# A change to a kernel

A Trainium2 kernel in raw Bass. Each change is traced through the code before it is run; then its result is given, and at the end why.

## The inputs

From the reference program:

~~~python
kernel_name = 'mk_seq_postln_d1_jaxref_r4_69a562'
_drawn_inputs = setup_inputs
def setup_inputs(seed: int=0):
    np.random.seed(seed)
    _w = jnp.asarray
    def _L0_attn_setup():
        import jax, jax.numpy as jnp
        import numpy as np
        B, L, D = (2, 512, 256)
        H, HD = (16, 64)
        LD = 64
        key = jax.random.key(seed)
        ks = jax.random.split(key, 6)
        s = lambda fan_in: 1.0 / np.sqrt(fan_in)
        x_bld = jax.random.normal(ks[0], (B, L, D), dtype=jnp.float32)
        Wq = jax.random.normal(ks[1], (D, H, HD), dtype=jnp.float32) * s(D)
        Wkv_down = jax.random.normal(ks[2], (D, LD), dtype=jnp.float32) * s(D)
        Wk_up = jax.random.normal(ks[3], (LD, H, HD), dtype=jnp.float32) * s(LD)
        Wv_up = jax.random.normal(ks[4], (LD, H, HD), dtype=jnp.float32) * s(LD)
        Wout = jax.random.normal(ks[5], (H, HD, D), dtype=jnp.float32) * s(H * HD)
        return {'x_bld': x_bld, 'Wq': Wq, 'Wkv_down': Wkv_down, 'Wk_up': Wk_up, 'Wv_up': Wv_up, 'Wout': Wout}
    _L0_attn_in = _L0_attn_setup()
    def _L0_ffn_setup():
        import math
        import jax, jax.numpy as jnp
        import numpy as np
        CAPACITY_FACTOR = 1.25
        key = jax.random.key(seed)
        ks = jax.random.split(key, 5)
        B, S, H, F, E = (4, 1024, 256, 256, 32)
        scale_in = 1.0 / math.sqrt(H)
        scale_mid = 1.0 / math.sqrt(F)
        return {'x': jax.random.normal(ks[0], (B, S, H), dtype=jnp.float32), 'w_router': jax.random.normal(ks[1], (H, E), dtype=jnp.float32) * scale_in, 'w_gate': jax.random.normal(ks[2], (E, H, F), dtype=jnp.float32) * scale_in, 'w_up': jax.random.normal(ks[3], (E, H, F), dtype=jnp.float32) * scale_in, 'w_down': jax.random.normal(ks[4], (E, F, H), dtype=jnp.float32) * scale_mid}
    _L0_ffn_in = _L0_ffn_setup()
    _d = {'L0_attn_x_bld': _L0_attn_in['x_bld'], 'L0_attn_Wq': _L0_attn_in['Wq'], 'L0_attn_Wkv_down': _L0_attn_in['Wkv_down'], 'L0_attn_Wk_up': _L0_attn_in['Wk_up'], 'L0_attn_Wv_up': _L0_attn_in['Wv_up'], 'L0_attn_Wout': _L0_attn_in['Wout'], 'L0_ffn_w_router': _L0_ffn_in['w_router'], 'L0_ffn_w_gate': _L0_ffn_in['w_gate'], 'L0_ffn_w_up': _L0_ffn_in['w_up'], 'L0_ffn_w_down': _L0_ffn_in['w_down']}
    _x0 = _d['L0_attn_x_bld']
    _d['L0_attn_x_bld'] = jax.random.normal(jax.random.fold_in(jax.random.key(seed), 1), (8, 1024, 256), dtype=_x0.dtype)
    del _x0
    return _d
def setup_inputs(seed=0):
    import zlib
    import numpy as np
    out = dict(_drawn_inputs(seed))
    spreads = {}
    factors = {}
    for name, (base, spread) in spreads.items():
        noise = np.random.default_rng([zlib.crc32(name.encode()), seed]).standard_normal(out[name].shape)
        drawn = base * np.exp(spread * noise) if base else spread * noise
        out[name] = jnp.asarray(drawn.astype(out[name].dtype))
    for name, factor in factors.items():
        out[name] = (out[name] * factor).astype(out[name].dtype)
    return out
~~~

## The kernel

This version passes the check below. Parts that the changes do not touch are left out, as marked.

~~~python
import math
from contextlib import ExitStack
import numpy as np
import concourse.bass as bass
from concourse import mybir
ALU = mybir.AluOpType
ACT = mybir.ActivationFunctionType
AX = mybir.AxisListType
F32 = mybir.dt.float32
F32R = mybir.dt.float32r
BF16 = mybir.dt.bfloat16
I32 = mybir.dt.int32
P = 128
BANK = 512
# ... lines 15 to 17 left out
def build_layer(nc, x, Wq, Wkv, Wk_up, Wv_up, Wout, w_router, w_gate, w_up, w_down, out):
    B, L, D = x.shape
    _, H, HD = Wq.shape
    LD = Wkv.shape[1]
    E, _, F = w_gate.shape
    T = B * L
    C = int(math.ceil(1.25 * T / E))
    NT = L // P
    NPAIR = H // 2
    KD = D // P
    KF = F // P
    HPB = BANK // P
    assert HD == 64 and LD == 64 and KD == 2 and KF == 2 and NT == 8 and D == 256 and C <= BANK
    SLOTS = E * C
    W = D + 2
    GATE, TOKEN = D, D + 1
    BLOCKS = [(r, min(P, C - r)) for r in range(0, C, P)]
    NB = len(BLOCKS)
    AHEAD = 8
    assert E % AHEAD == 0
    PAIRS = B * NPAIR
    NSLOT = 12
    SLOT = [(0, j) for j in range(HPB)] + [(1, j) for j in range(NT)]
    first_query = lambda t: P * max(0, SLOT[t][1] - HPB * SLOT[t][0])
    on_diagonal = lambda t: SLOT[t][1] >= HPB * SLOT[t][0]
    UNITS = ([(h, i, 0) for i in range(HPB) for h in range(2)]
             + [(h, i, k) for i in range(HPB, NT) for k in range(2) for h in range(2)])
    NU = len(UNITS)
    UNITS_AT = [range(2 * t, 2 * t + 2) for t in range(NSLOT)]
    assert NU == 2 * NSLOT
    kept_by = lambda n: n // NSLOT * NT + sum(on_diagonal(t) for t in range(n % NSLOT + 1))
    NPROBS = 6
    NHEADS = NPAIR + 1
    NADD = 11
    ADDS_OF = [2, 2, 3, 4, 5, 5, 6, 7, 8, 9, 10, 11]
    slots_x = nc.dram_tensor("slots_x", [SLOTS, W], F32, kind="Internal").ap()
# ... lines 54 to 56 left out
    with ExitStack() as ctx:
        def sb(name, shape, dt=F32, stack=ctx):
            return stack.enter_context(nc.sbuf_tensor(name, shape, dt))
        def sem(name):
            return ctx.enter_context(nc.semaphore(name))
        turned_ps = [ctx.enter_context(nc.psum_tensor(f"turned_ps{i}", [P, 2, BANK], F32)) for i in range(2)]
        row_ps = [ctx.enter_context(nc.psum_tensor(f"row_ps{i}", [P, BANK], F32)) for i in range(2)]
        value_ps = ctx.enter_context(nc.psum_tensor("value_ps", [P, BANK], F32))
        misc_ps = ctx.enter_context(nc.psum_tensor("misc_ps", [P, BANK], F32))
        ident = sb("ident", [P, P])
        stat6 = sb("stat6", [P, 16, 6])
        mean_var = sb("mean_var", [P, 16, 2])
        var_eps = sb("var_eps", [P, 16])
# ... lines 70 to 75 stand in the diff
        ones_bf = sb("ones_bf", [P, P], BF16, attn)
# ... lines 77 to 90 stand in the diff
        probs = sb("probs", [P, NPROBS, 2, BANK], F32, attn)
        sums = [sb(f"sums{c}", [P, 2, BANK], F32, attn) for c in range(2)]
        unit_max = sb("unit_max", [P, NT, 2], F32, attn)
        neg_max = [sb(f"neg_max{c}", [P, NT], F32, attn) for c in range(2)]
        max_rows = [sb(f"max_rows{c}", [NT, P], F32R, attn) for c in range(2)]
# ... lines 96 to 98 left out
        headsT = sb("headsT", [P, NHEADS, L], F32, attn)
        x1 = sb("x1", [P, NT, W], F32, attn)
        x1T = sb("x1T", [P, KD, L], F32, attn)
        lat_full = x1T[0:LD, 0, :]
# ... lines 103 to 105 left out
        wkv2 = sb("wkv2", [P, KD, 2 * LD], F32, attn)
        wkv_hi = sb("wkv_hi", [P, KD, 2 * LD], F32R, attn)
        wkv_lo = sb("wkv_lo", [P, KD, 2 * LD], F32R, attn)
        wr = sb("wr", [P, KD, E], F32, attn)
        logit = sb("logit", [P, NT, E], F32, attn)
        work_a = sb("work_a", [P, NT, E], F32, attn)
        work_b = sb("work_b", [P, NT, E], F32, attn)
        onehot = sb("onehot", [P, NT, E], BF16, attn)
        earlier = sb("earlier", [P, NT, E], BF16, attn)
# ... lines 115 to 120 stand in the diff
            at[0] += cols
            return room[:, at[0] - cols:at[0]]
        wq_in = carve(KD * H * HD).rearrange("p (k n) -> p k n", k=KD)
        wqT = carve(NPAIR * D)
        wk_in = carve(H * HD)
        wv_in = carve(H * HD)
        wkT = carve(NPAIR * LD)
        wvT = carve(NPAIR * LD)
        wout_in = x1[:, :, 0:D]
        ZR = 2
# ... lines 131 to 138 stand in the diff
        ex_y = sb("ex_y", [P, 4, NB, D], F32, tail)
        neg_mean = sb("neg_mean", [P, 4 * NB], F32, tail)
        shift = sb("shift", [P, 4 * NB], F32, tail)
        tail.close()
        const_ready = sem("const_ready")
        w_loaded = sem("w_loaded")
        zeroed = sem("zeroed")
        first_full = sem("first_full")
# ... lines 147 to 152 stand in the diff
        xT_hi_done = sem("xT_hi_done")
        lat_hi_done = sem("lat_hi_done")
        lat_full_done = sem("lat_full_done")
        q_hi_done = sem("q_hi_done")
        rows_full = sem("rows_full")
        max_done = sem("max_done")
# ... lines 159 to 168 left out
        normalised = sem("normalised")
# ... lines 170 to 175 left out
        alone_ready = sem("alone_ready")
        alone_stored = sem("alone_stored")
# ... lines 178 to 183 left out
        ex_loaded = [sem(f"ex_loaded{i}") for i in range(AHEAD)]
# ... lines 185 to 193 left out
        ex_sent = [sem(f"ex_sent{i}") for i in range(4)]
        FIRST_USES = ([("wqT", c) for c in range(4)] + [("wkT", 0), ("wvT", 0)]
# ... lines 196 to 199 left out
        FIRST = {u: i for i, u in enumerate(FIRST_USES)}
        first_bank = lambda n: turned_ps[n // 2 % 2][:, n % 2, :]
        EARLY, LATE = {}, {}
        for gp in range(PAIRS):
            b, p = divmod(gp, NPAIR)
            late = {t: [] for t in range(NSLOT)}
            late[0].append(("maxT", gp, 1))
            if gp + 1 < PAIRS:
                late[1].append(("q", gp + 1, 1))
                EARLY[gp, 4] = [("maxT", gp + 1, 0)]
            if gp:
                late[3].append(("sums", gp - 1, 1))
            late[6].append(("sums", gp, 0))
            if gp + 2 < PAIRS:
                late[9 if p == NPAIR - 2 else 8].append(("q", gp + 2, 0))
            if b and p == 0:
                for i in range(NT):
                    late[4 + i].append(("proj", b - 1, i))
            if b and p == 1:
                for t, use in zip((2, 5, 7, 9), [("x1T", b - 1, hf, kd) for hf in range(2) for kd in range(KD)]):
                    late[t].append(use)
                late[11].append(("logits", b - 1))
            if b and p == 2:
                late[7].append(("pos", b - 1))
            if b + 1 < B and p == NPAIR - 2:
                for t, c in zip((2, 5, 7, 8), (0, 2, 1, 3)):
                    late[t].append(("xT", b + 1, c))
                late[10].append(("lat", b + 1, 0))
                late[11].append(("lat", b + 1, 1))
            if b + 1 < B and p == NPAIR - 1:
                late[5].append(("keys", b + 1))
# ... lines 231 to 256 stand in the diff
            return (e * NB + n) % 2, (e * NB + n) // 2
        ex_ring = [row_ps[0], row_ps[1], value_ps, misc_ps]
        NCONST = 17
        block = ctx.enter_context(nc.Block())
        @block.sync
        def _(sp):
            sp.dma_start(wq_in, Wq.rearrange("(k p) h e -> p k (h e)", p=P)).then_inc(w_loaded, 16)
            sp.dma_start(wk_in[0:LD, :], Wk_up.rearrange("c h e -> c (h e)")).then_inc(w_loaded, 16)
            sp.dma_start(wv_in[0:LD, :], Wv_up.rearrange("c h e -> c (h e)")).then_inc(w_loaded, 16)
            sp.dma_start(wout_in, Wout.rearrange("(j h) e o -> (h e) j o", h=2)).then_inc(w_loaded, 16)
            sp.dma_start(wkv2[:, :, 0:LD], Wkv.rearrange("(k p) c -> p k c", p=P)).then_inc(w_loaded, 16)
            sp.dma_start(wkv2[:, :, LD:], Wkv.rearrange("(k p) c -> p k c", p=P)).then_inc(w_loaded, 16)
            sp.dma_start(wr[:, :, :], w_router.rearrange("(k p) e -> p k e", p=P)).then_inc(w_loaded, 16)
            for b in range(2):
                sp.dma_start(x_in[b][:, :, :], x_tiles[b]).then_inc(x_loaded[b], 16)
            sp.wait_ge(const_ready, 2)
            zero_view = slots_x.rearrange("(n r p) w -> n p r w", r=ZR, p=P)
            for n in range(zero_view.shape[0]):
                sp.dma_start(zero_view[n], zero_rows).then_inc(zeroed, 16)
            def load_q_max(gp, c):
                cols = slice(c * BANK, (c + 1) * BANK)
                sp.wait_ge(q_hi_done, 2 * gp + c + 1)
                for h in range(2):
                    sp.dma_start(q_max[0:LD, c, h, :].bitcast(F32), q_hl[gp % 2][h * LD:(h + 1) * LD, h, cols].bitcast(F32)
                                 ).then_inc(q_max_loaded[c], 16)
                wait_emptied(sp, ("maxT", gp, c))
                sp.dma_start(q_max[LD:LD + 1, c, :, :].rearrange("p h q -> p (h q)").bitcast(F32),
                             max_rows[c][:, :].bitcast(F32)).then_inc(q_max_loaded[c], 16)
            load_q_max(0, 0)
            for gp in range(PAIRS):
                b, p = divmod(gp, NPAIR)
                if gp:
                    sp.wait_ge(turned_full, NSLOT * gp)
                load_q_max(gp, 1)
                if gp + 1 < PAIRS:
                    sp.wait_ge(turned_full, NSLOT * gp + HPB)
                    load_q_max(gp + 1, 0)
                if b and p == 2:
                    sp.wait_ge(alone_ready, b)
                    sp.dma_start(out_tiles[b - 1], x_in[(b - 1) % 2][:, :, :]).then_inc(alone_stored, 16)
# ... lines 297 to 319 stand in the diff
        def _(pool):
            nc.gpsimd.memset(zero_rows[:, :, 0:TOKEN], 0.0).then_inc(const_ready, 1)
            nc.gpsimd.memset(zero_rows[:, :, TOKEN:W].bitcast(I32), int(FAR)).then_inc(const_ready, 1)
            nc.gpsimd.memset(mean_var[:, :, :], 0.0).then_inc(const_ready, 1)
            nc.gpsimd.iota(token_i[:, :], [[P, NT]], base=0, channel_multiplier=1).then_inc(const_ready, 1)
# ... lines 325 to 331 left out
            nc.gpsimd.iota(expert_i[:, :], [[1, E]], base=-E, channel_multiplier=0).then_inc(const_ready, 1)
# ... lines 333 to 355 left out
            def add_probs(gp, t):
# ... lines 357 to 363 left out
                if c == 0 and j == 0:
                    if gp:
                        pool.wait_ge(misc_full, MISC["sums", gp - 1, 0] + 1)
                    nc.gpsimd.tensor_copy(sums[0][:, :, 0:P], now[:, :, 0:P]).then_inc(added, 1)
                elif j == 1:
                    if c == 1 and gp:
                        pool.wait_ge(misc_full, MISC["sums", gp - 1, 1] + 1)
# ... lines 371 to 377 left out
            def divide(gp, c):
# ... lines 379 to 381 left out
                nc.gpsimd.tensor_tensor(dst, dst, rinv_rows[c][:, :], ALU.mult).then_inc(normalised, 1)
# ... lines 383 to 399 left out
            def send(b, i):
                pool.wait_ge(send_ready, b + 1)
                nc.gpsimd.indirect_dma_start(
                    out=slots_x, out_offset=bass.IndirectOffsetOnAxis(ap=send_idx[:, i:i + 1], axis=0),
                    in_=x1[:, i, :], in_offset=None, bounds_check=SLOTS - 1, oob_is_err=False).then_inc(sent, 16)
# ... lines 405 to 421 left out
            for i in range(NT):
                send(LAST, i)
            pool.wait_ge(sent, 16 * NT * B)
            pool.wait_ge(alone_stored, 16 * B)
            def root(e):
                part = slice(e % 4 * NB, (e % 4 + 1) * NB)
# ... lines 428 to 433 left out
            def send_back(e):
                pool.wait_ge(ex_o_ready, e + 1)
                for n, (r0, nr) in enumerate(BLOCKS):
                    nc.gpsimd.indirect_dma_start(
                        out=out_rows, out_offset=bass.IndirectOffsetOnAxis(
                            ap=ex_x[0:nr, e % AHEAD, n, TOKEN:W].bitcast(I32), axis=0),
                        in_=ex_y[0:nr, e % 4, n, :], in_offset=None, bounds_check=T - 1, oob_is_err=False
                        ).then_inc(ex_sent[e % 4], 16)
            for e in range(0, E, 2):
# ... lines 443 to 446 left out
            for u in range(2):
                send_back(E - 2 + u)
        @block.tensor
        def _(pe):
            def take(use):
                if use in FIRST:
                    n = FIRST[use]
# ... lines 454 to 464 stand in the diff
                bank = take(("wqT", c))
                for k in range(4):
                    j, kd = 2 * c + k // 2, k % 2
                    mm = nc.tensor.transpose(bank[:, k * P:(k + 1) * P], wq_in[:, kd, j * P:(j + 1) * P], ident[:, :])
                mm.then_inc(first_full, 1)
            for name, w in (("wkT", wk_in), ("wvT", wv_in)):
                bank = take((name, 0))
                for j in range(NPAIR):
                    mm = nc.tensor.transpose(bank[:, j * LD:(j + 1) * LD], w[0:LD, j * P:(j + 1) * P], ident[0:LD, 0:LD])
                mm.then_inc(first_full, 1)
# ... lines 475 to 478 left out
            for h in range(2):
                rows = slice(h * HD, (h + 1) * HD)
                for kd in range(KD):
                    bank = take(("A", h, kd))
                    for j in range(NPAIR):
                        mm = nc.tensor.matmul(bank[:, j * LD:(j + 1) * LD],
                                              wqT[rows, j * D + kd * P:j * D + (kd + 1) * P],
                                              wkT[rows, j * LD:(j + 1) * LD], start=True, stop=True)
                    mm.then_inc(first_full, 1)
            for h in range(2):
                rows = slice(h * HD, (h + 1) * HD)
                for c in range(4):
                    bank = take(("V", h, c))
                    for j in (2 * c, 2 * c + 1):
                        mm = nc.tensor.matmul(bank[rows, (j % 2) * D:(j % 2 + 1) * D], wvT[rows, j * LD:(j + 1) * LD],
                                              wout_in[rows, j, :], start=True, stop=True)
                    mm.then_inc(first_full, 1)
# ... lines 496 to 501 left out
            def turn_x(b, c):
# ... lines 503 to 509 left out
                mm.then_inc(full_of(use), 1)
            def make_latents(b, hf):
# ... lines 512 to 515 left out
                product(bank, wkv_hi, wkv_lo, hf).then_inc(full_of(use), 1)
            def turn_latents(b):
# ... lines 518 to 522 left out
                mm.then_inc(full_of(use), 1)
            def project_q(gp, hf):
# ... lines 525 to 531 left out
                product(bank, fold_hi[:, :, w], fold_lo[:, :, w], hf).then_inc(full_of(use), 1)
            def row_scores(gp, u):
# ... lines 534 to 536 left out
                if u in (0, 2 * HPB):
                    wait_emptied(pe, ("q", gp, u // (2 * HPB)))
                    if gp % NPAIR == 0:
                        wait_emptied(pe, ("lat", b, u // (2 * HPB)))
                if n >= 2:
                    pe.wait_ge(max_done, n - 1)
# ... lines 543 to 546 left out
            def turn_max(gp, c):
                use = ("maxT", gp, c)
                bank = take(use)
                if c == 0:
                    pe.wait_ge(max_done, gp * NU + 2 * HPB)
                else:
                    pe.wait_ge(max_combined, gp + 1)
                nc.tensor.transpose(bank[0:NT, 0:P], neg_max[c][:, :], ident[:, :]).then_inc(misc_full, 1)
# ... lines 555 to 570 left out
            def values(n0):
                for n in (n0, n0 + 1):
                    gp, t = divmod(n, NSLOT)
                    c, j = SLOT[t]
                    b = gp // NPAIR
                    if j == 0:
                        if 2 * gp + c:
                            pe.wait_ge(value_free, 2 * gp + c)
                        if gp % NPAIR == 0 and c == 0:
# ... lines 580 to 585 left out
                    for h in range(2):
                        mm = nc.tensor.matmul(value_ps[h * LD:(h + 1) * LD, q0:BANK], lat_keys[b % 2][:, j, :],
                                              probs[:, n % NPROBS, h, q0:BANK], start=(j == 0),
                                              stop=(j == HPB * (c + 1) - 1))
                mm.then_inc(values_done, 1)
            def total(gp, c):
                use = ("sums", gp, c)
                bank = take(use)
                pe.wait_ge(added, gp * NADD + (HPB if c == 0 else NADD))
                for h in range(2):
                    mm = nc.tensor.matmul(bank[h * LD:(h + 1) * LD, :], ones_f[:, :], sums[c][:, h, :], start=True, stop=True)
# ... lines 597 to 608 stand in the diff
                pe.wait_ge(x1_ready, b * 2 + hf + 1)
                for k in range(HPB):
                    mm = nc.tensor.transpose(bank[:, k * P:(k + 1) * P], x1[:, hf * HPB + k, kd * P:(kd + 1) * P], ident[:, :])
                mm.then_inc(full_of(use), 1)
            def route(b):
                use = ("logits", b)
                bank = take(use)
                for i in range(NT):
                    for kd in range(KD):
                        mm = nc.tensor.matmul(bank[:, i * E:(i + 1) * E], x1T[:, kd, i * P:(i + 1) * P],
                                              wr[:, kd, :], start=(kd == 0), stop=(kd == KD - 1))
                mm.then_inc(full_of(use), 1)
            def count(b):
                use = ("pos", b)
                bank = take(use)
                pe.wait_ge(onehot_ready, b + 1)
                nc.tensor.matmul(bank[:, 0:NT * E], before_bf[:, :], onehot[:, :, :].rearrange("p t e -> p (t e)"),
                                 start=True, stop=False)
                for d in range(1, NT):
                    nc.tensor.matmul(bank[:, d * E:NT * E], ones_bf[:, :],
                                     onehot[:, 0:NT - d, :].rearrange("p t e -> p (t e)"), start=False, stop=False)
# ... lines 630 to 636 stand in the diff
            for hf in range(2):
                make_latents(0, hf)
            for gp, hf in ((0, 0), (0, 1), (1, 0)):
                project_q(gp, hf)
            turn_latents(0)
            for u in range(NU):
# ... lines 643 to 646 left out
            for gp in range(PAIRS):
                for t in range(NSLOT):
# ... lines 649 to 651 left out
                    if gp + 1 < PAIRS:
# ... lines 653 to 656 left out
                    for use in LATE[gp, t]:
                        STAGES[use[0]](*use[1:])
            values(PAIRS * NSLOT - 2)
            for use in ENDING:
                if use[0] == "logits":
                    for kd in range(KD):
# ... lines 663 to 669 stand in the diff
                if e:
                    pe.wait_ge(ex_t_ready, e)
                for kd in range(KD):
                    for n, (r0, nr) in enumerate(BLOCKS):
                        mm = nc.tensor.transpose(ex_ring[kd][:, r0:r0 + nr], ex_x[0:nr, k, n, kd * P:(kd + 1) * P],
                                                 ident[0:nr, 0:nr])
                mm.then_inc(ex_t_full, 1)
            def gate_and_up(e):
                pe.wait_ge(ex_t_ready, e + 1)
                for f in range(KF):
                    if e:
                        pe.wait_ge(ex_h_ready[f], e)
                    for m in range(2):
                        for kd in range(KD):
                            mm = nc.tensor.matmul(turned_ps[f][:, m, 0:C],
                                                  ex_w[e % AHEAD][:, m, kd, f * P:(f + 1) * P], ex_xT[:, e % 4, kd, :],
                                                  start=(kd == 0), stop=(kd == KD - 1))
                    mm.then_inc(ex_g_full, 1)
            def down(e):
                for f in range(KF):
                    pe.wait_ge(ex_h_ready[f], e + 1)
                for n, (r0, nr) in enumerate(BLOCKS):
# ... lines 692 to 694 left out
                    for f in range(KF):
                        mm = nc.tensor.matmul(ex_ring[2 + bank][0:nr, 0:D], ex_h[:, e % 4, f, r0:r0 + nr],
                                              ex_w[e % AHEAD][:, 2, f, :], start=(f == 0), stop=(f == KF - 1))
# ... lines 698 to 700 left out
            for e in range(0, E, 2):
# ... lines 702 to 708 left out
        def _(act):
            for name, dst in (("wkT", wkT), ("wvT", wvT)):
                use = (name, 0)
                bank = wait_full(act, use)
                nc.scalar.copy(dst, bank).then_inc(free_of(use), 1)
# ... lines 714 to 719 left out
            for h in range(2):
                rows = slice(h * HD, (h + 1) * HD)
                for c in range(4):
                    use = ("V", h, c)
                    bank = wait_full(act, use)
                    nc.scalar.copy(fold_v[rows, 2 * c:2 * c + 2, :].rearrange("p j n -> p (j n)"), bank[rows, :]
                                   ).then_inc(free_of(use), 1)
            def high_x(b, c):
                bank = wait_full(act, ("xT", b, c))
                nc.scalar.copy(xT_hi[:, c // 2, (c % 2) * BANK:(c % 2 + 1) * BANK], bank).then_inc(xT_hi_done, 1)
# ... lines 730 to 739 left out
            def copy_x1T(b, hf, kd):
                use = ("x1T", b, hf, kd)
                bank = wait_full(act, use)
                nc.scalar.copy(x1T[:, kd, hf * BANK:(hf + 1) * BANK], bank).then_inc(free_of(use), 1)
# ... lines 744 to 754 left out
            def copy_heads(gp, c):
                if gp >= NHEADS and gp % NPAIR == 1 and c == 0:
                    act.wait_ge(misc_full, MISC["proj", gp // NPAIR - 1, NT - 1] + 1)
                last = gp * NSLOT + (HPB - 1 if c == 0 else NSLOT - 1)
                act.wait_ge(values_done, last // 2 + 1)
                nc.scalar.copy(headsT[:, gp % NHEADS, c * BANK:(c + 1) * BANK], value_ps[:, :]).then_inc(value_free, 1)
            def pass_alone(b, i):
                act.wait_ge(x1_ready, b * 2 + i // HPB + 1)
                act.wait_ge(alone_scale, b * 2 + i // HPB + 1)
                ins = nc.scalar.activation(x_in[b % 2][:, i, :], x1[:, i, 0:D], ACT.Identity, scale=alone[:, 2, i:i + 1])
                if i == NT - 1:
                    ins.then_inc(alone_ready, 1)
# ... lines 767 to 776 left out
            for gp in range(PAIRS):
                b, p = divmod(gp, NPAIR)
                for t in range(NSLOT):
# ... lines 780 to 784 left out
                    for use in EARLY.get((gp, t), []) + LATE[gp, t]:
                        if use[0] in STAGES:
                            STAGES[use[0]](*use[1:])
                    if b and p == 2:
                        if t < NT:
                            pass_alone(b - 1, t)
                        if t == 2:
                            gate_exponentials(b - 1)
            copy_heads(PAIRS - 1, 1)
# ... lines 794 to 802 stand in the diff
                    nc.scalar.activation(ex_s[:, e % 4, f, :], turned_ps[f][:, 0, 0:C], ACT.Silu).then_inc(ex_s_ready, 1)
            def normalise_out(e):
                act.wait_ge(shift_ready, e + 1)
                for n, (r0, nr) in enumerate(BLOCKS):
                    k = e % 4 * NB + n
                    last = nc.scalar.activation(ex_y[0:nr, e % 4, n, :], ex_y[0:nr, e % 4, n, :], ACT.Identity,
                                                bias=shift[0:nr, k:k + 1], scale=rstd[0:nr, k:k + 1])
                last.then_inc(ex_o_ready, 1)
            for e in range(0, E, 2):
# ... lines 812 to 816 left out
            for u in range(2):
                normalise_out(E - 2 + u)
        @block.vector
        def _(dve):
# ... lines 821 to 828 left out
            for c in range(4):
                use = ("wqT", c)
                bank = wait_full(dve, use)
                nc.vector.tensor_copy(wqT[:, c * BANK:(c + 1) * BANK], bank).then_inc(free_of(use), 1)
            for h in range(2):
                for kd in range(KD):
                    use = ("A", h, kd)
                    part = lambda w: w[:, kd, :].rearrange("p (j h c) -> p j h c", h=2, c=LD)[:, :, h, :]
                    dve.wait_ge(fold_hi_done, h * KD + kd + 1)
                    bank = wait_full(dve, use)
                    nc.vector.scalar_tensor_tensor(part(fold_lo), bank.rearrange("p (j c) -> p j c", c=LD),
                                                   float(HD) ** -0.5, part(fold_hi).bitcast(F32),
                                                   ALU.mult, ALU.subtract).then_inc(free_of(use), 1)
            def low_x(b, c):
# ... lines 843 to 846 left out
                nc.vector.tensor_tensor(xT_lo[:, c // 2, cols], bank, xT_hi[:, c // 2, cols].bitcast(F32),
                                        ALU.subtract).then_inc(free_of(use), 1)
            def low_latents(b, hf):
# ... lines 850 to 854 left out
                nc.vector.tensor_tensor(lat_lo[b % 2][0:LD, cols], bank[0:LD, :], lat_hi[b % 2][0:LD, cols].bitcast(F32),
                                        ALU.subtract).then_inc(free_of(use), 1)
            def copy_keys(b):
                use = ("keys", b)
                bank = wait_full(dve, use)
                nc.vector.tensor_copy(lat_keys[b % 2][:, :, :].rearrange("p j c -> p (j c)"), bank).then_inc(free_of(use), 1)
            def low_q(gp, hf):
# ... lines 862 to 867 left out
                nc.vector.tensor_tensor(q[0:LD, 1, cols], bank[LD:, :], q[LD:, 1, cols].bitcast(F32), ALU.subtract
                                        ).then_inc(free_of(use), 1)
            def row_max(gp, u):
# ... lines 871 to 874 left out
                at = h * HPB + i % HPB
                if u in (0, 2 * HPB) and gp:
                    dve.wait_ge(misc_full, MISC["maxT", gp - 1, c] + 1)
                dst = neg_max[0][:, at:at + 1] if c == 0 else unit_max[:, at, k:k + 1]
                dve.wait_ge(rows_full, n + 1)
                if k * BANK + width == (i + 1) * P:
                    nc.vector.tensor_tensor_reduce(masked_row[n % 2][:, 0:width], row_ps[n % 2][:, 0:width], future[:, BANK - width:],
                                                   scale=-1.0, scalar=-MASKED, op0=ALU.add, op1=ALU.min, accum_out=dst
                                                   ).then_inc(max_done, 1)
                else:
                    nc.vector.tensor_reduce(dst, row_ps[n % 2][:, 0:width], AX.X, ALU.max, negate=True
                                            ).then_inc(max_done, 1)
                if u == NU - 1:
                    dve.wait_ge(max_done, n + 1)
                    nc.vector.tensor_reduce(neg_max[1][:, :], unit_max[:, :, :], AX.X, ALU.min).then_inc(max_combined, 1)
            def copy_max(gp, c):
# ... lines 891 to 894 left out
                nc.vector.tensor_copy(max_rows[c][:, :], bank[0:NT, 0:P]).then_inc(misc_free, 1)
            def invert(gp, c):
                use = ("sums", gp, c)
                n = 2 * gp + c
                bank = wait_full(dve, use)
                nc.vector.transpose(sums_cols[:, :], bank).then_inc(free_of(use), 1)
                wait_emptied(dve, use)
                nc.vector.reciprocal(rinv[:, :], sums_cols[:, :].rearrange("p (n q) -> p n q", q=32)[:, :, 0]
                                     ).then_inc(inverse_done, 1)
                dve.wait_ge(inverse_done, n + 1)
                if gp:
                    dve.wait_ge(normalised, n - 1)
# ... lines 907 to 914 stand in the diff
                    dve.wait_ge(sent, 16 * NT * b)
# ... lines 916 to 921 stand in the diff
                    statistics(b, i)
            def variance(b, hf):
                tiles = slice(hf * HPB, (hf + 1) * HPB)
                settle()
                for i in range(hf * HPB, (hf + 1) * HPB):
                    last = nc.vector.bn_aggr(mean_var[:, i, :], stat6[:, i, :])
                step(last)
                settle()
                nc.vector.tensor_scalar(var_eps[:, tiles], mean_var[:, tiles, 1], EPS, None, ALU.add).then_inc(var_ready, 1)
            def normalise(b, hf):
                dve.wait_ge(rstd_ready, b * 2 + hf + 1)
                for i in range(hf * HPB, (hf + 1) * HPB):
                    last = nc.vector.tensor_scalar(x1[:, i, 0:D], x1[:, i, 0:D], mean_var[:, i, 0:1], rstd[:, i:i + 1],
                                                   ALU.subtract, ALU.mult)
                last.then_inc(x1_ready, 1)
            over = lambda k: rt[:, k, :].unsqueeze(2).to_broadcast([P, NT, E])
            each = expert_m[:, :].unsqueeze(1).to_broadcast([P, NT, E])
            def choose(b):
                use = ("logits", b)
                bank = wait_full(dve, use)
                nc.vector.tensor_copy(logit[:, :, :].rearrange("p t e -> p (t e)"), bank[:, 0:NT * E]).then_inc(free_of(use), 1)
# ... lines 943 to 953 left out
            def place(b):
                use = ("pos", b)
                dve.wait_ge(gate_exp, b + 1)
                step(nc.vector.tensor_reduce(rt[:, 1, :], work_b[:, :, :], AX.X, ALU.add))
# ... lines 958 to 960 left out
                nc.vector.tensor_tensor(work_a[:, :, :], onehot[:, :, :],
                                        bank[:, 0:NT * E].rearrange("p (t e) -> p t e", e=E), ALU.mult
                                        ).then_inc(free_of(use), 1)
                wait_emptied(dve, use)
                step(nc.vector.tensor_reduce(in_tiles[:, :], onehot[:, :, :].rearrange("p t e -> p e t"), AX.X, ALU.add))
                settle()
                step(nc.vector.tensor_tensor(earlier[:, :, :], earlier[:, :, :],
                                             in_tiles[:, :].unsqueeze(1).to_broadcast([P, NT, E]), ALU.add))
                step(nc.vector.tensor_reduce(rt[:, 4, :], work_a[:, :, :], AX.X, ALU.add))
                settle()
                step(nc.vector.scalar_tensor_tensor(rt[:, 5, :], rt[:, 3, :], float(C), rt[:, 4, :], ALU.mult, ALU.add))
                step(nc.vector.tensor_scalar(rt[:, 7, :], rt[:, 4, :], float(C), FAR, ALU.is_ge, ALU.mult))
                settle()
                step(nc.vector.scalar_tensor_tensor(rt[:, 8, :], rt[:, 5, :], float(SLOTS), rt[:, 7, :], ALU.add, ALU.add))
                nc.vector.tensor_scalar(x1[:, :, GATE], rt[:, 2, :], 0.5, None, ALU.mult)
                step(nc.vector.tensor_copy(x1[:, :, TOKEN].bitcast(I32), token_f[:, :]))
                settle()
# ... lines 978 to 984 stand in the diff
                low_latents(0, hf)
            for gp, hf in ((0, 0), (0, 1), (1, 0)):
                low_q(gp, hf)
            copy_keys(0)
            for u in range(NU):
                row_max(0, u)
            copy_max(0, 0)
            for gp in range(PAIRS):
                b, p = divmod(gp, NPAIR)
                for t in range(NSLOT):
                    for use in EARLY.get((gp, t), []):
                        STAGES[use[0]](*use[1:])
                    if gp + 1 < PAIRS:
                        for u in UNITS_AT[t]:
                            row_max(gp + 1, u)
                    for use in LATE[gp, t]:
                        if use[0] in STAGES:
                            STAGES[use[0]](*use[1:])
                    if b and (p, t) in ((0, 8), (1, 0)):
                        variance(b - 1, p)
                    if b and (p, t) in ((0, 10), (1, 2)):
                        normalise(b - 1, p)
# ... lines 1007 to 1016 stand in the diff
                nc.vector.tensor_copy(ex_xT[:, e % 4, 1, :], ex_ring[1][:, 0:C]).then_inc(ex_t_ready, 1)
            def hidden(e):
                for f in range(KF):
                    dve.wait_ge(ex_s_ready, e * KF + f + 1)
                    nc.vector.tensor_tensor(ex_h[:, e % 4, f, :], ex_s[:, e % 4, f, :], turned_ps[f][:, 1, 0:C],
                                            ALU.mult).then_inc(ex_h_ready[f], 1)
            def add_to_rows(e):
                part = slice(e % 4 * NB, (e % 4 + 1) * NB)
                if e >= 4:
                    dve.wait_ge(ex_sent[e % 4], 16 * NB * (e // 4))
                for n, (r0, nr) in enumerate(BLOCKS):
                    bank, _ = y_use(e, n)
                    row = ex_x[0:nr, e % AHEAD, n, :]
                    dve.wait_ge(ex_y_full, e * NB + n + 1)
                    last = nc.vector.scalar_tensor_tensor(ex_y[0:nr, e % 4, n, :], ex_ring[2 + bank][0:nr, 0:D],
                                                          row[:, GATE:TOKEN], row[:, 0:D], ALU.mult, ALU.add)
                    last.then_inc(ex_y_free[bank], 1)
                for n, (r0, nr) in enumerate(BLOCKS):
                    bank, uses = y_use(e, n)
                    dve.wait_ge(ex_y_free[bank], uses + 1)
                    last = nc.vector.bn_stats(stat6[0:nr, e % 4 * NB + n, :], ex_y[0:nr, e % 4, n, :])
                step(last)
                settle()
                for n, (r0, nr) in enumerate(BLOCKS):
                    last = nc.vector.bn_aggr(mean_var[0:nr, e % 4 * NB + n, :], stat6[0:nr, e % 4 * NB + n, :])
# ... lines 1042 to 1044 left out
                nc.vector.tensor_scalar(var_eps[:, part], mean_var[:, part, 1], EPS / 4, None, ALU.add
# ... lines 1046 to 1057 left out
_OUT = "layer_out"
def kernel(**inputs):
# ... lines 1060 to 1063 left out
    for name in _INS:
        a = np.ascontiguousarray(inputs[name])
        arrays["in_" + name] = a
        aps.append(nc.dram_tensor("in_" + name, a.shape, mybir.dt.from_np(a.dtype), kind="ExternalInput").ap())
    aps.append(nc.dram_tensor(_OUT, inputs["L0_attn_x_bld"].shape, F32, kind="ExternalOutput").ap())
# ... lines 1069 to 1071 left out
~~~

## The check

Each version is built for the chip and then run in the instruction-level simulator with its race detector on. The run must end, and the outputs must be finite and agree with the reference within bounds. A version can fail by a data race, a semaphore race, a deadlock, NaN or inf, wrong values, a read of memory that it has not written, or a refusal by the build. The simulator fills memory that was never written with NaN and refuses most reads of bytes that still belong to an earlier tile. The race detector takes semaphore waits and drains, with what follows from them, as order. Queue order serves between TensorE's matmuls and transposes, except in the row-tile case below; on another engine it does not order a compute instruction's write after an earlier compute instruction's read, whatever the distance. It also counts as data races, when nothing orders them, two engines on one PSUM bank and 32-partition quadrant, reads included; two matmuls from different row tiles of one tiling mode into one bank and quadrant; and two Pool instructions in which different Q7 cores both read or both write the same 16 partitions, the cores being counted from each operand's start partition. A wait on an engine's compute instruction covers its earlier compute instructions. Most reads of SBUF or PSUM bytes last written under another tensor's name are refused, padding included.

## Change 1, to the kernel above

~~~diff
--- before.py
+++ after.py
@@ -70,6 +70,10 @@
         rstd = sb("rstd", [P, 16])
         minus_half = sb("minus_half", [P, 16])
         attn = ExitStack()
+        xT_hi = sb("xT_hi", [P, KD, L], F32R, attn)
+        xT_lo = sb("xT_lo", [P, KD, L], F32R, attn)
+        fold_hi = sb("fold_hi", [P, KD, NPAIR * P], F32R, attn)
+        fold_lo = sb("fold_lo", [P, KD, NPAIR * P], F32R, attn)
         future = sb("future", [P, BANK], F32, attn)
         masked_row = [sb(f"masked_row{i}", [P, BANK], BF16, attn) for i in range(2)]
         before_bf = sb("before_bf", [P, P], BF16, attn)
@@ -77,14 +81,9 @@
         ones_f = sb("ones_f", [P, LD], F32, attn)
         expert_m = sb("expert_m", [P, E], F32, attn)
         expert_i = sb("expert_i", [P, E], I32, attn)
-        x_in = [sb(f"x_in{i}", [P, NT, D], F32, attn) for i in range(2)]
-        xT_hi = sb("xT_hi", [P, KD, L], F32R, attn)
-        xT_lo = sb("xT_lo", [P, KD, L], F32R, attn)
         lat_hi = [sb(f"lat_hi{i}", [P, L], F32R, attn) for i in range(2)]
         lat_lo = [sb(f"lat_lo{i}", [LD + 1, L], F32R, attn) for i in range(2)]
         lat_keys = [sb(f"lat_keys{i}", [P, NT, LD], F32, attn) for i in range(2)]
-        fold_hi = sb("fold_hi", [P, KD, NPAIR * P], F32R, attn)
-        fold_lo = sb("fold_lo", [P, KD, NPAIR * P], F32R, attn)
         fold_v = sb("fold_v", [P, NPAIR, D], F32, attn)
         q_hl = [sb(f"q_hl{i}", [P, 2, L], F32R, attn) for i in range(2)]
         q_max = sb("q_max", [LD + 1, 2, 2, BANK], F32R, attn)
@@ -115,6 +114,7 @@
         in_tiles = sb("in_tiles", [P, E], F32, attn)
         rt = sb("rt", [P, 10, NT], F32, attn)
         send_idx = sb("send_idx", [P, NT], I32, attn)
+        x_in = [sb(f"x_in{i}", [P, NT, D], F32, attn) for i in range(2)]
         room = headsT[:, :, :].rearrange("p t d -> p (t d)")
         at = [0]
         def carve(cols):
@@ -131,8 +131,9 @@
         zero_rows = carve(ZR * W).rearrange("p (r w) -> p r w", r=ZR)
         attn.close()
         tail = ExitStack()
+        EARLY_W = 5
+        ex_w = [sb(f"ex_w{k}", [P, 3, 2, D], F32, tail) for k in range(AHEAD)]
         ex_x = sb("ex_x", [P, AHEAD, NB, W], F32, tail)
-        ex_w = [sb(f"ex_w{k}", [P, 3, 2, D], F32, tail) for k in range(AHEAD)]
         ex_xT = sb("ex_xT", [P, 4, KD, C], F32, tail)
         ex_s = sb("ex_s", [P, 4, KF, C], F32, tail)
         ex_h = sb("ex_h", [P, 4, KF, C], F32, tail)
@@ -147,6 +148,8 @@
         first_free = [sem(f"first_free{i}") for i in range(4)]
         misc_full = sem("misc_full")
         misc_free = sem("misc_free")
+        end_full = sem("end_full")
+        end_free = [sem(f"end_free{i}") for i in range(3)]
         x_loaded = [sem(f"x_loaded{i}") for i in range(2)]
         wkv_split = sem("wkv_split")
         fold_hi_done = sem("fold_hi_done")
@@ -231,26 +234,34 @@
             for t in range(NSLOT):
                 LATE[gp, t] = late[t]
         LAST = B - 1
-        ENDING = ([("sums", PAIRS - 1, 1)] + [("proj", LAST, i) for i in range(NT)]
+        for t, i in zip((1, 2, 3, 5, 7, 8, 9, 10), range(NT)):
+            LATE[PAIRS - 1, t].append(("proj", LAST, i))
+        ENDING = ([("sums", PAIRS - 1, 1)] + [("rest", LAST, i) for i in range(NT)]
                   + [("x1T", LAST, hf, kd) for hf in range(2) for kd in range(KD)] + [("logits", LAST), ("pos", LAST)])
+        END = {u: i for i, u in enumerate(ENDING)}
+        end_bank = lambda n: (row_ps[0], row_ps[1], misc_ps)[n % 3][:, :]
         MISC_USES = [("maxT", 0, 0)]
         for gp in range(PAIRS):
             for t in range(NSLOT):
                 MISC_USES += EARLY.get((gp, t), []) + LATE[gp, t]
-        MISC_USES += ENDING
         MISC = {u: i for i, u in enumerate(MISC_USES)}
         assert len(MISC) == len(MISC_USES)
         def wait_full(eng, use):
             if use in FIRST:
                 eng.wait_ge(first_full, FIRST[use] + 1)
                 return first_bank(FIRST[use])
+            if use in END:
+                eng.wait_ge(end_full, END[use] + 1)
+                return end_bank(END[use])
             eng.wait_ge(misc_full, MISC[use] + 1)
             return misc_ps[:, :]
         def free_of(use):
-            return first_free[FIRST[use] % 4] if use in FIRST else misc_free
+            return first_free[FIRST[use] % 4] if use in FIRST else end_free[END[use] % 3] if use in END else misc_free
         def wait_emptied(eng, use):
             if use in FIRST:
                 eng.wait_ge(first_free[FIRST[use] % 4], FIRST[use] // 4 + 1)
+            elif use in END:
+                eng.wait_ge(end_free[END[use] % 3], END[use] // 3 + 1)
             else:
                 eng.wait_ge(misc_free, MISC[use] + 1)
         def y_use(e, n):
@@ -297,23 +308,33 @@
                 if b and p == 3 and b + 1 < B:
                     sp.wait_ge(alone_stored, 16 * b)
                     sp.dma_start(x_in[(b + 1) % 2][:, :, :], x_tiles[b + 1]).then_inc(x_loaded[(b + 1) % 2], 16)
+            def load_weights(e):
+                k = e % AHEAD
+                for m, w in enumerate((w_gate, w_up, w_down)):
+                    sp.dma_start(ex_w[k][:, m], w[e].rearrange("(k p) f -> p k f", p=P)).then_inc(ex_loaded[k], 16)
+            def load_rows(e):
+                k = e % AHEAD
+                for n, (r0, nr) in enumerate(BLOCKS):
+                    sp.dma_start(ex_x[0:nr, k, n, :], slots_x[e * C + r0:e * C + r0 + nr, :]).then_inc(ex_loaded[k], 16)
+            sp.wait_ge(alone_stored, 16 * LAST)
+            for e in range(EARLY_W):
+                load_weights(e)
             sp.wait_ge(alone_ready, B)
             sp.dma_start(out_tiles[LAST], x_in[LAST % 2][:, :, :]).then_inc(alone_stored, 16)
             sp.wait_ge(sent, 16 * NT * B)
             sp.wait_ge(routed, B)
-            sp.wait_ge(misc_free, len(MISC))
+            for n in range(3):
+                sp.wait_ge(end_free[n], (len(ENDING) - n + 2) // 3)
             sp.wait_ge(gate_exp, B)
+            for e in range(AHEAD):
+                load_rows(e)
+                if e >= EARLY_W:
+                    load_weights(e)
             sp.wait_ge(alone_stored, 16 * B)
-            def load_expert(e):
-                k = e % AHEAD
-                for m, w in enumerate((w_gate, w_up, w_down)):
-                    sp.dma_start(ex_w[k][:, m], w[e].rearrange("(k p) f -> p k f", p=P)).then_inc(ex_loaded[k], 16)
-                for n, (r0, nr) in enumerate(BLOCKS):
-                    sp.dma_start(ex_x[0:nr, k, n, :], slots_x[e * C + r0:e * C + r0 + nr, :]).then_inc(ex_loaded[k], 16)
-            for e in range(E):
-                if e >= AHEAD:
-                    sp.wait_ge(ex_sent[e % 4], 16 * NB * ((e - AHEAD) // 4 + 1))
-                load_expert(e)
+            for e in range(AHEAD, E):
+                sp.wait_ge(ex_sent[e % 4], 16 * NB * ((e - AHEAD) // 4 + 1))
+                load_weights(e)
+                load_rows(e)
             for k in range(4):
                 sp.wait_ge(ex_sent[k], 16 * NB * (E // 4))
         @block.gpsimd
@@ -454,11 +475,20 @@
                     if n >= 4:
                         pe.wait_ge(first_free[n % 4], n // 4)
                     return first_bank(n)
+                if use in END:
+                    n = END[use]
+                    if n >= 3:
+                        pe.wait_ge(end_free[n % 3], n // 3)
+                    elif n < 2:
+                        pe.wait_ge(max_done, PAIRS * NU)
+                    else:
+                        pe.wait_ge(misc_free, len(MISC))
+                    return end_bank(n)
                 if MISC[use]:
                     pe.wait_ge(misc_free, MISC[use])
                 return misc_ps[:, :]
             def full_of(use):
-                return first_full if use in FIRST else misc_full
+                return first_full if use in FIRST else end_full if use in END else misc_full
             pe.wait_ge(const_ready, NCONST)
             pe.wait_ge(w_loaded, 16 * 7)
             for c in range(4):
@@ -597,12 +627,21 @@
                 mm.then_inc(full_of(use), 1)
             def project_out(b, i):
                 bank = take(("proj", b, i))
+                pairs = NPAIR if b < LAST else NPAIR - 1
                 if i % HPB == 0:
-                    pe.wait_ge(normalised, 2 * (NPAIR * (b + 1) - 1) + i // HPB + 1)
-                for j in range(NPAIR):
+                    pe.wait_ge(normalised, 2 * (NPAIR * b + pairs - 1) + i // HPB + 1)
+                for j in range(pairs):
                     mm = nc.tensor.matmul(bank[:, 0:D], headsT[:, (NPAIR * b + j) % NHEADS, i * P:(i + 1) * P], fold_v[:, j, :],
-                                          start=(j == 0), stop=(j == NPAIR - 1))
+                                          start=(j == 0), stop=(j == pairs - 1))
                 mm.then_inc(misc_full, 1)
+            def project_rest(b, i):
+                use = ("rest", b, i)
+                bank = take(use)
+                j = NPAIR - 1
+                if i % HPB == 0:
+                    pe.wait_ge(normalised, 2 * (NPAIR * b + j) + i // HPB + 1)
+                nc.tensor.matmul(bank[:, 0:D], headsT[:, (NPAIR * b + j) % NHEADS, i * P:(i + 1) * P], fold_v[:, j, :],
+                                 start=True, stop=True).then_inc(full_of(use), 1)
             def turn_x1(b, hf, kd):
                 use = ("x1T", b, hf, kd)
                 bank = take(use)
@@ -630,7 +669,7 @@
                 nc.tensor.matmul(bank[:, 0:NT * E], ones_bf[:, :], earlier[:, :, :].rearrange("p t e -> p (t e)"),
                                  start=False, stop=True).then_inc(full_of(use), 1)
             STAGES = {"xT": turn_x, "lat": make_latents, "keys": turn_latents, "q": project_q, "maxT": turn_max,
-                      "sums": total, "proj": project_out, "x1T": turn_x1, "logits": route, "pos": count}
+                      "sums": total, "proj": project_out, "rest": project_rest, "x1T": turn_x1, "logits": route, "pos": count}
             for c in (0, 2, 1, 3):
                 turn_x(0, c)
             pe.wait_ge(wkv_split, 2)
@@ -663,7 +702,8 @@
                         wait_emptied(pe, ("x1T", LAST, 1, kd))
                 STAGES[use[0]](*use[1:])
             pe.wait_ge(routed, B)
-            pe.wait_ge(misc_free, len(MISC))
+            for use in ENDING[-3:]:
+                wait_emptied(pe, use)
             def transpose_rows(e):
                 k = e % AHEAD
                 pe.wait_ge(ex_loaded[k], (e // AHEAD + 1) * (16 * (3 + NB)))
@@ -794,9 +834,9 @@
             for hf in range(2):
                 for kd in range(KD):
                     copy_x1T(LAST, hf, kd)
-                for i in range(hf * HPB, (hf + 1) * HPB):
-                    pass_alone(LAST, i)
             gate_exponentials(LAST)
+            for i in range(NT):
+                pass_alone(LAST, i)
             def activate(e):
                 for f in range(KF):
                     act.wait_ge(ex_g_full, e * KF + f + 1)
@@ -907,8 +947,16 @@
                 nc.vector.transpose(rinv_rows[c][:, :], rinv[:, :].unsqueeze(2).to_broadcast([P, BANK // 32, 32])
                                     ).then_inc(inverse_rows, 1)
             def statistics(b, i):
-                wait_emptied(dve, ("proj", b, i))
+                wait_emptied(dve, ("proj" if b < LAST else "rest", b, i))
                 step(nc.vector.bn_stats(stat6[:, i, :], x1[:, i, 0:D]))
+            def add_rest(b, i):
+                use = ("rest", b, i)
+                bank = wait_full(dve, use)
+                nc.vector.tensor_tensor(x1[:, i, 0:D], bank[:, 0:D], x1[:, i, 0:D], ALU.add).then_inc(free_of(use), 1)
+                if i % HPB:
+                    statistics(b, i - 1)
+                if i % HPB == HPB - 1:
+                    statistics(b, i)
             def add_x(b, i):
                 use = ("proj", b, i)
                 if b and i == 0:
@@ -916,6 +964,8 @@
                 dve.wait_ge(x_loaded[b % 2], 16 * (b // 2 + 1))
                 bank = wait_full(dve, use)
                 nc.vector.tensor_tensor(x1[:, i, 0:D], bank[:, 0:D], x_in[b % 2][:, i, :], ALU.add).then_inc(free_of(use), 1)
+                if b == LAST:
+                    return
                 if i % HPB:
                     statistics(b, i - 1)
                 if i % HPB == HPB - 1:
@@ -978,7 +1028,7 @@
                 nc.vector.tensor_scalar(token_f[:, :], token_f[:, :], float(L), None, ALU.add).then_inc(routed, 1)
                 nc.vector.tensor_copy(send_idx[:, :], rt[:, 8, :]).then_inc(send_ready, 1)
             STAGES = {"xT": low_x, "lat": low_latents, "keys": copy_keys, "q": low_q, "maxT": copy_max, "sums": invert,
-                      "proj": add_x, "logits": choose, "pos": place}
+                      "proj": add_x, "rest": add_rest, "logits": choose, "pos": place}
             for c in (0, 2, 1, 3):
                 low_x(0, c)
             for hf in range(2):
@@ -1007,10 +1057,12 @@
             for use in ENDING:
                 if use[0] in STAGES:
                     STAGES[use[0]](*use[1:])
-                if use[0] == "proj" and use[2] in (HPB - 1, NT - 1):
-                    variance(LAST, use[2] // HPB)
-                if use[0] == "proj" and use[2] in (HPB, NT - 1):
-                    normalise(LAST, use[2] // (NT - 1))
+                if use[0] == "rest" and use[2] == HPB - 1:
+                    variance(LAST, 0)
+                if use[0] == "rest" and use[2] == NT - 1:
+                    normalise(LAST, 0)
+                    variance(LAST, 1)
+                    normalise(LAST, 1)
             def copy_rows(e):
                 dve.wait_ge(ex_t_full, e + 1)
                 nc.vector.tensor_copy(ex_xT[:, e % 4, 0, :], ex_ring[0][:, 0:C])
~~~

### Trace

1. Hunks in order.
- xT_hi, xT_lo, fold_hi and fold_lo move to the head of the `attn` stack, and x_in moves to its end.
- In `tail`, ex_w comes before ex_x, with `EARLY_W = 5`.
- New semaphores are end_full and end_free[0..2].
- Eight `proj` uses of the last batch enter LATE[63, t]. ENDING gets `rest` uses and leaves MISC. Its banks rotate over row_ps[0], row_ps[1] and misc_ps. The helper functions gain an END arm.
- SP loads five weight sets early and splits rows from weights.
- PE take/full_of gain END arms, project_out takes 7 pairs for LAST, project_rest adds pair 7, and the waits before the experts change.
- ACT runs gate_exponentials(LAST) before pass_alone(LAST).
- DVE gets add_rest, an early return in add_x, and another variance/normalise order.

2. Space. C = ceil(1.25·8192/32) = 320, NB = 3, W = 258. Each of the four moved tensors is 2·1024·4 = 8192 B, so they cover relative bytes 0..32768. One ex_w is 3·2·256·4 = 6144 B, and five end at 30720. The early loads therefore touch only xT_hi, xT_lo, fold_hi and most of fold_lo; `future` begins at 32768. The attn tensors are reordered without growth.

3. Is anything still reading those four when SP writes ex_w? The added wait `alone_stored, 16 * LAST` concerns batch 6, whose store is issued at gp 58, and would be too early alone. SP is past its gp loop, though. At gp 63 load_q_max(63, 1) executed `sp.wait_ge(q_hi_done, 2 * gp + c + 1)` = 128, which follows the ACT copy of q(63,1). That projection is the last `q` use (LATE[62,1]), and the latents of batch 7 were made at gp 54. The PE readers are therefore complete, by the chain matmul, misc_full, ACT, q_hi_done. DVE's low_x and fold_lo work precedes PE's own reads. The product bodies are left out; their visible operands include fold_hi and fold_lo. The early loads are ordered.

4. Does a tail tensor meet x_in, which is still being stored to `out`? ex_w ends at 49152, ex_x (8·3·258·4 = 24768) at 73920, ex_xT/ex_s/ex_h at 104640, and ex_y at 116928. Ahead of x_in stand at least 37888 up to expert_i, then lat_hi, lat_lo, lat_keys, fold_v, q_hl and q_max to 91136, probs to 115712, sums to 123904, then headsT, 36864 more. x_in starts beyond 160000. So load_rows may precede `alone_stored, 16 * B`.

5. Rows and weights 5..7 overwrite `future`, expert_m, lat_*, fold_v and q_hl. SP first waits for alone_ready 8, sent 1024, routed 8, all end_free and gate_exp 8. The last fold_v reader is rest 7 and the last before_bf/ones_bf reader is pos, both inside end_free. expert_m is read in choose, before pos. The q_hl DMA reads finished before PE's turned scores needed q_max. pass_alone(LAST) is covered by alone_ready.

6. END counts. There are 15 uses: sums 0, rest 1..8, x1T 9..12, logits 13, pos 14. SP's targets are (15+2)//3 = 5, 16//3 = 5 and 15//3 = 5, and each residue has five uses. take for n = 3 waits end_free[0] ≥ 1 and for n = 14 end_free[2] ≥ 4 (use 11). Each semaphore has one outstanding increment, so no wait can be met by another's. `ENDING[-3:]` is 12, 13, 14, one per bank.

7. First END uses. n = 0, 1 wait max_done 64·24 = 1536, the last row_max, so row_ps is unread. n = 2 waits misc_free len(MISC); the last MISC use is proj 7 at t = 10. Between row_ps, misc_ps and the concurrent DVE reads no bank is shared.

8. Is DVE's read of x1[:, i] in add_rest ordered after add_x's write? The Trainium skill warns, on the Vector engine, that a same-engine read-after-write is not safe without a semaphore. add_x increments misc_free. For rest 0, PE had taken proj 1 with `pe.wait_ge(misc_free, MISC[use])`, which includes proj 0; DVE then waits end_full of rest 0. From rest 1 on PE has waited for all of misc_free, so proj 7 is also covered. Closed through PE.

9. statistics(LAST, i-1) waits for `rest` i-1 emptied; for i = 3 both 2 and 3 run. variance(LAST,0) settles those bn_stats before normalise(LAST,0) rewrites tiles 0..3. Rest 7 then leads to normalise 0, variance 1, normalise 1. x1_ready therefore still rises first half first, and normalise 0 needs only the first var_ready.

10. Products. For LAST project_out waits 2·(56+7-1)+1 = 125 at i = 0 and 126 at i = 4, the divides of pair 62. project_rest waits 127 and 128, pair 63. Heads 56..62 lie in slots 2..8 and pair 63 in slot 0, so the copy of pair 63 does not touch what project_out reads. Pairs 0..6 plus x, then pair 7, give the same sum.

11. Early add_x(7, 0) at gp 63, t = 1. x_loaded[1] wants 64: batches 1, 3, 5, 7, the last issued at gp 51. `sent, 16 * NT * b` wants 896, batch 6's sends. ACT's reads of x1 in pass_alone(6), at gp 58, precede its copy_heads(62), which feeds the divide that PE waits for. The overwrite of x1 is ordered.

12. Can PE block at t = 1? It waits for divide(62,0), whose sums use was at gp 62, t = 6. In other batches this wait comes at t = 4, and the second-half wait at 8, now 7. A cycle would need Pool to place that divide or batch 6's sends behind probabilities of pair 63 that PE has not yet scored. Pool's schedule is left out. invert(63,0) at t = 6 needs normalised 125 anyway. No printed line makes a cycle; the risk remains unproved.

13. x1T in route: PE waits x1T(1,0) and (1,1); take of logits waits for use 10, and take of use 12 waited for use 9. All four copies are in. ACT copies them before gate_exponentials, which needs choose, which needs logits: no cycle. pass_alone later needs only x1_ready and alone_scale, and place waits only for gate_exp.

14. ex_loaded[k]: weights 48 plus rows 48 make 96, which PE waits in full even when split. For e = 8, SP waits ex_sent before refilling slot 0. slots_x is read only after sent 1024. Scatter into `out` by Pool still waits alone_stored 128.

15. Nothing printed fails. The riskiest new access is the early DMA into ex_w[0..4] over xT and fold; q_hi_done 128 in load_q_max(63, 1) closes it. The residual doubt is Pool's unseen order against the wait for 125 at t = 1. The forecast is a pass.

Verdict before the run: it passes the check (chance of passing: 82 in 100).

### Result

The version passed the check. It also gave the right result on a Trainium2 chip.

## Why change 1 passed

A near version failed with a data race:

~~~text
RaceCondition: Single-core race (core 0)
WRITE(ex_x) without proper synchronization with prior op READ(x_in1) that updates alone_stored to 128, but this WRITE only waited on alone_stored >= 112. Both are SDMA packets (numbered per (queue, engine) ring, over the whole run, in the order their producers registered them): prior is packets on HWDGE queue of SP (qSPDynamicHW) engines 0,1,2,3,4,5,6,7,8,9,10,11,12,13,14,15 (#461 on engine 0); current is packets on HWDGE queue of SP (qSPDynamicHW) engines 0,1,2,3,4,5,6,7,8,9,10,11,12,13,14,15 (#464 on engine 0): the two DMAs spray these bytes over their engines differently (or the simulator d [cut]
[cut]
~~~

From that version to this one:

~~~diff
--- before.py
+++ after.py
@@ -82,5 +82,4 @@
         expert_m = sb("expert_m", [P, E], F32, attn)
         expert_i = sb("expert_i", [P, E], I32, attn)
-        x_in = [sb(f"x_in{i}", [P, NT, D], F32, attn) for i in range(2)]
         lat_hi = [sb(f"lat_hi{i}", [P, L], F32R, attn) for i in range(2)]
         lat_lo = [sb(f"lat_lo{i}", [LD + 1, L], F32R, attn) for i in range(2)]
@@ -116,4 +115,5 @@
         rt = sb("rt", [P, 10, NT], F32, attn)
         send_idx = sb("send_idx", [P, NT], I32, attn)
+        x_in = [sb(f"x_in{i}", [P, NT, D], F32, attn) for i in range(2)]
         room = headsT[:, :, :].rearrange("p t d -> p (t d)")
         at = [0]
~~~

The easiest place to break was `load_rows(e)`, which SP now issues before `sp.wait_ge(alone_stored, 16 * B)`, while the store of `x_in[LAST % 2]`, that is x_in1, may still be reading. The tail tensors reuse the bytes of `attn`, so only placement keeps the two apart.

In this version ex_x occupies relative bytes 49152 to 73920 and ex_y ends at 116928; only neg_mean and shift, 48 bytes each, follow it. x_in is allocated after headsT and starts beyond 160000.

In the near version x_in followed expert_i. x_in0 took 37888 to 46080 and x_in1 took 46080 to 54272, so ex_x overlapped x_in1 from its first slot. The message names WRITE(ex_x) against READ(x_in1), with `alone_stored` at 128 needed and 112 waited for. 112 is `16 * LAST`, from the wait before the early weights. The only lines that differ are the ones that move x_in.

The deciding rule is that a write over bytes a DMA may still read must be ordered after that DMA's completion, here by its full completion count, when the two DMAs spray these bytes over their engines differently. It comes from the message, and the Trainium skill's DMA page agrees that DMAs from one queue are not ordered without their semaphore. This version also gave the right result on the chip.

The trace in hindsight. Step 4 decided it: its sums recount (73920 for the end of ex_x, 116928 for ex_y, 37888 through expert_i), and they separate ex_x from x_in.

Step 13 has one false phrase, "place waits only for gate_exp": the printed `place` also has `wait_emptied(dve, use)`. This adds no cycle.

Step 15 ranked the early weight loads as riskiest. The near run shows that the row loads over x_in were the place that actually broke.

Step 12 rested on Pool's left-out order, step 3 on the left-out body of `product`, and step 9 on the unprinted maker of `rstd_ready`. The pass settles the doubt of step 12: the wait for 125 at t = 1 closes no cycle.

To carry over. When loads into an overlaid region are moved ahead of a store's completion wait, add up the byte ranges of the new tensors and of the tensor that store still reads; an earlier wait on the same semaphore covers only the earlier stores.
